# A change to a kernel

A Trainium2 kernel in raw Bass. Each change is traced through the code before it is run; then its result is given, and at the end why.

## The inputs

From the reference program:

~~~python
kernel_name = 'mk_adj_ffn_d2_adj_r2_054f98'
~~~

The reference program's inputs, by name, type and shape:

~~~text
x: float32 [64, 128, 128]
adj: int32 [64, 128, 128]
L0_gnn_W: float32 [128, 128]
L0_gnn_a: float32 [256]
L0_ffn_router_w1: float32 [128, 64]
L0_ffn_router_b1: float32 [64]
L0_ffn_router_w2: float32 [64, 6]
L0_ffn_router_b2: float32 [6]
L0_ffn_expert_w1: float32 [6, 128, 128]
L0_ffn_expert_b1: float32 [6, 128]
L0_ffn_expert_w2: float32 [6, 128, 128]
L0_ffn_expert_b2: float32 [6, 128]
L0_ffn_expert_w3: float32 [6, 128, 128]
L0_ffn_expert_b3: float32 [6, 128]
L1_gnn_W: float32 [128, 128]
L1_gnn_a: float32 [256, 1]
L1_ffn_Wr: float32 [128, 8]
L1_ffn_br: float32 [8]
L1_ffn_W1: float32 [8, 128, 256]
L1_ffn_b1: float32 [8, 256]
L1_ffn_W2: float32 [8, 256, 128]
L1_ffn_b2: float32 [8, 128]
L1_ffn_gamma: float32 [128]
L1_ffn_beta: float32 [128]
~~~

## The kernel

This version passes the check below. Parts that the changes do not touch are left out, as marked.

~~~python
import concourse.bass as bass
from concourse import mybir
F32 = mybir.dt.float32
F32R = mybir.dt.float32r
BF16 = mybir.dt.bfloat16
I32 = mybir.dt.int32
U32 = mybir.dt.uint32
ALU = mybir.AluOpType
ACT = mybir.ActivationFunctionType
AX = mybir.AxisListType.X
P = 128
NG = 64
GG = 4
N = NG // GG
GW = GG * P
E0 = 6
RH = 64
E1 = 8
# ... lines 19 to 25 left out
CAPACITY = float(-(-NG * P * 5 // (4 * E1)))
# ... lines 27 to 33 left out
LEAD = {"norm0": 3, "attn0": 2, "route": 1, "experts": 0, "attn1": -1, "pool": -2}
# ... lines 35 to 45 left out
def norm_stage(nc, name):
# ... lines 47 to 55 left out
    st["shift"] = nc.alloc_sbuf_tensor(name + "_shift", [P, GG], F32)
    st["shift0"] = nc.alloc_sbuf_tensor(name + "_shift0", [P, GG], F32)
    st["rstd_ready"] = nc.alloc_semaphore(name + "_rstd_ready")
    st["shift_step"] = nc.alloc_semaphore(name + "_shift_step")
# ... lines 60 to 62 left out
def norm_measure(st, v, src, g, moments_used):
    for t in range(GG):
        last = v.bn_stats(st["stats"][:, t, :], src(t))
# ... lines 66 to 70 left out
        last = v.bn_aggr(st["mv"][:, t, :], st["stats"][:, t, :])
# ... lines 72 to 78 left out
def norm_shift(st, p, minus_one, g):
    p.wait_ge(st["rstd_ready"], g + 1)
    p.tensor_tensor(st["shift0"][:, :], st["mv"][:, :, 0], st["rstd"][:, :], ALU.mult).then_inc(st["shift_step"], 1)
    p.wait_ge(st["shift_step"], 2 * g + 1)
    p.tensor_tensor(st["shift"][:, :], st["shift0"][:, :], minus_one[:, :], ALU.mult)\
        .then_inc(st["shift_step"], 1)
def norm_apply_act(st, a, dst, src, g):
    a.wait_ge(st["shift_step"], 2 * g + 2)
    for t in range(GG):
        last = a.activation(dst(t), src(t), ACT.Identity, bias=st["shift"][:, t:t + 1],
                            scale=st["rstd"][:, t:t + 1])
    last.then_inc(st["xn_ready"], 1)
def norm_apply(st, v, dst, src, g):
    v.wait_ge(st["rstd_ready"], g + 1)
    for t in range(GG):
        last = v.tensor_scalar(dst(t), src(t), st["mv"][:, t, 0:1], st["rstd"][:, t:t + 1],
                               ALU.subtract, ALU.mult)
    last.then_inc(st["xn_ready"], 1)
def attn_stage(nc, name, bank, parts):
# ... lines 98 to 100 left out
    def sem(what):
        return nc.alloc_semaphore(name + "_" + what)
    st["norm"] = norm_stage(nc, name)
    st["bank"] = bank
# ... lines 105 to 112 left out
    st["src"] = sb("src", P, BF16)
# ... lines 114 to 145 left out
def part_of(st, q):
    return st["src"][:, :].rearrange("p (w t k) -> p t w k", w=2, t=GG)[:, :, :, q]
def attn_pe_transpose_x(st, pe, ident, src, g, source_ready, value):
    pe.wait_ge(source_ready, value)
    need(pe, st["y_ready"], g)
    for t in range(GG):
        last = pe.transpose(st["bank"][:, t * P:(t + 1) * P], src[:, t * P:(t + 1) * P], ident[:, :])
# ... lines 153 to 156 left out
        last = pe.matmul(st["part"](t)[:, 0:WIDE], st["xT"][:, t * P:(t + 1) * P], st["wc"][:, :],
                         start=True, stop=True, skip_group_check=True)
    last.then_inc(st["wh_done"], 1)
def attn_pe_rows(st, pe, identb, g):
    pe.wait_ge(st["split_step"], 4 * g + 4)
    pe.transpose(st["bank"].bitcast(BF16)[:, 0:P], st["src"][:, :], identb[:, :]).then_inc(st["rows_done"], 1)
def attn_pe_scores(st, pe, identb, mask, spread, g):
    pe.wait_ge(st["rows_ready"], g + 1)
    pe.matmul(st["bank"][:, :], identb[:, :], mask[:, cols(g)], start=True, stop=False, skip_group_check=True)
    pe.matmul(st["bank"][:, :], st["rows"][:, :], spread[:, 0, :, :].rearrange("p t d -> p (t d)"), start=False,
              stop=False, skip_group_check=True)
    for t in range(GG):
        last = pe.matmul(st["bank"][:, t * P:(t + 1) * P], spread[:, 1, t, :], st["rows"][:, :], start=False,
                         stop=True, skip_group_check=True)
    last.then_inc(st["z_done"], 1)
def attn_pe_transpose_probs(st, pe, ident, g):
    pe.wait_ge(st["pr_ready"], g + 1)
    for t in range(GG):
        last = pe.transpose(st["bank"][:, t * P:(t + 1) * P], st["pr"][:, t * P:(t + 1) * P], ident[:, :])
# ... lines 176 to 180 left out
        last = pe.matmul(st["part"](t)[:, 0:P + 1], st["prT"][:, s], st["wh"][:, t, 0:P + 1],
                         start=True, stop=True, skip_group_check=True)
    last.then_inc(st["agg_done"], 1)
def attn_act_xT(st, a, g):
    a.wait_ge(st["xT_done"], g + 1)
    need(a, st["wh_done"], g)
    a.activation(st["xT"][:, :], st["bank"][:, :], ACT.Copy).then_inc(st["xT_ready"], 1)
def attn_act_rows(st, a, g):
    a.wait_ge(st["rows_done"], g + 1)
    need(a, st["z_done"], g)
    a.activation(st["rows"][:, :], st["bank"].bitcast(BF16)[:, 0:P], ACT.Copy).then_inc(st["rows_ready"], 1)
def attn_act_z(st, a, g):
    a.wait_ge(st["z_done"], g + 1)
    need(a, st["elu_ready"], g)
    a.activation(st["lk"][:, :], st["bank"][:, :], ACT.Copy).then_inc(st["z_ready"], 1)
def attn_act_exp(st, a, g):
# ... lines 197 to 199 left out
    for t in range(GG):
        s = slice(t * P, (t + 1) * P)
        last = a.activation(st["pr"][:, s], st["lk"][:, s], ACT.Exp, bias=st["nm"][:, t:t + 1])
    last.then_inc(st["pr_ready"], 1)
def attn_act_prT(st, a, g):
    a.wait_ge(st["prT_done"], g + 1)
    need(a, st["x_ready"], g)
    a.activation(st["prT"][:, :], st["bank"][:, :], ACT.Copy).then_inc(st["prT_ready"], 1)
def attn_act_elu(st, a, g):
    a.wait_ge(st["y_ready"], g + 1)
    a.activation(st["lk"][:, :], st["y"][:, :], ACT.Exp).then_inc(st["yexp_ready"], 1)
    a.wait_ge(st["yexp_ready"], g + 1)
    a.activation(st["lk"][:, :], st["lk"][:, :], ACT.Relu, bias=1.0, scale=-1.0).then_inc(st["yneg_ready"], 1)
def attn_dve_wh(st, v, g):
# ... lines 214 to 217 left out
    v.tensor_tensor(st["wh"][:, :, 1:P + 3], st["parts"][:, :, 0:WIDE],
                    st["norm"]["rstd"][:, :].unsqueeze(2).broadcast_to([P, GG, WIDE]), ALU.mult)\
        .then_inc(st["wh_ready"], 1)
def attn_dve_max(st, v, g):
    v.wait_ge(st["z_ready"], g + 1)
    v.scalar_tensor_tensor(st["lk"][:, :], st["lk"][:, :], SLOPE, st["lk"][:, :], ALU.mult, ALU.max)\
# ... lines 224 to 226 left out
    v.tensor_reduce(st["nm"][:, :], tiles(st["lk"][:, :]), AX, ALU.max, negate=True).then_inc(st["nm_ready"], 1)
def attn_dve_y(st, v, g):
    v.wait_ge(st["agg_done"], g + 1)
    v.reciprocal(st["rsum"][:, :], st["parts"][:, :, 0]).then_inc(st["rsum_ready"], 1)
    v.wait_ge(st["rsum_ready"], g + 1)
    v.tensor_tensor(tiles(st["y"][:, :]), st["parts"][:, :, 1:P + 1], per_tile(st["rsum"][:, :]), ALU.mult)\
        .then_inc(st["y_ready"], 1)
def attn_dve_elu(st, v, g):
    v.wait_ge(st["yneg_ready"], g + 1)
    v.scalar_tensor_tensor(st["prT"][:, :], st["lk"][:, :], -1.0, st["y"][:, :], ALU.mult, ALU.max)\
        .then_inc(st["elu_ready"], 1)
def attn_pool_split(st, p, zero, g):
    p.wait_ge(st["wh_ready"], g + 1)
    need(p, st["rows_done"], g)
    p.tensor_tensor(part_of(st, 0), scores_of(st), zero[:, :, :], ALU.add).then_inc(st["split_step"], 1)
    p.wait_ge(st["split_step"], 4 * g + 1)
    p.tensor_tensor(st["rest"][:, :, :], scores_of(st), part_of(st, 0), ALU.subtract).then_inc(st["split_step"], 1)
    p.wait_ge(st["split_step"], 4 * g + 2)
    p.tensor_tensor(part_of(st, 1), st["rest"][:, :, :], zero[:, :, :], ALU.add).then_inc(st["split_step"], 1)
    p.wait_ge(st["split_step"], 4 * g + 3)
    p.tensor_tensor(part_of(st, 2), st["rest"][:, :, :], part_of(st, 1), ALU.subtract).then_inc(st["split_step"], 1)
def attn_pool_residual(st, p, x, src, const_ready, g):
    settle(p, const_ready)
    p.wait_ge(st["elu_ready"], g + 1)
    p.tensor_tensor(x[:, cols(g)], src, st["prT"][:, :], ALU.add).then_inc(st["x_ready"], 1)
def build(nc, A, out):
    def sb(name, shape, dt=F32):
        return nc.alloc_sbuf_tensor(name, shape, dt)
    def sem(name):
        return nc.alloc_semaphore(name)
    bank = [nc.alloc_psum_tensor("bank%d" % b, [P, GW], F32)[:, :] for b in range(4)]
    wide = nc.alloc_psum_tensor("wide", [P, 4 * GW], F32)
    bank += [wide[:, b * GW:(b + 1) * GW] for b in range(4)]
    b_h2, b_h1, b_out, b_pool, b_at0, b_parts, b_at1, b_misc = bank
# ... lines 261 to 263 left out
    x = sb("x", [P, NG * P])
    shift3 = sb("shift3", [P, NG])
    rstd3 = sb("rstd3", [P, NG])
    xnT3 = sb("xnT3", [P, NG * P])
    xin = sb("xin", [P, 2, GW])
    xe = sb("xe", [P, 2, GW])
    mask = sb("mask", [P, NG * P], BF16)
    adj_in = sb("adj_in", [P, 2, GW], I32)
    ident = sb("ident", [P, P])
    identb = sb("identb", [P, P], BF16)
    ones = sb("ones", [P, P])
# ... lines 275 to 280 left out
    zero = sb("zero", [P, GG, 2])
    at0 = attn_stage(nc, "at0", b_at0, at0_parts)
    at1 = attn_stage(nc, "at1", b_at1, at1_parts)
    rn = norm_stage(nc, "route")
    pn = norm_stage(nc, "pool")
    r_xn = sb("r_xn", [P, GW])
    p_xn = sb("p_xn", [P, GW])
# ... lines 288 to 328 left out
    W2 = sb("W2", [P, E1, FF])
    msum = sb("msum", [P, NG])
    wr = sb("wr", [P, E1])
    br = sb("br", [NG, E1])
    gamma = sb("gamma", [P, P])
    beta = sb("beta", [P, P])
    hd = sb("hd", [NG, 12, E1])
    top8 = sb("top8", [NG, 8])
    top8i = sb("top8i", [NG, 8], U32)
    pairs = sb("pairs", [NG, 4])
    diag = sb("diag", [NG, 4, NG])
    gw = sb("gw", [P, 2 * NG])
    gidx = sb("gidx", [P, 2 * NG], I32)
    fn = norm_stage(nc, "final")
    brsrc = sb("brsrc", [E1 * FC + E1, P])
    brpart = sb("brpart", [E1 * FC + E1, 3, P], BF16)
    brrest = sb("brrest", [E1 * FC + E1, P])
    b1row = sb("b1row", [P, E1, FC * P], BF16)
    b2row = sb("b2row", [P, E1, P], BF16)
# ... lines 348 to 350 left out
    br_dram = nc.dram_tensor("br_scratch", (3, (E1 * FC + E1) * P), BF16).ap()
    hid = [at0["lk"], at0["pr"], p_xn, w2[:, 0:GG, :].rearrange("p a d -> p (a d)")]
    up_bank = [bank[0], bank[1], bank[4], bank[5]]
    down_bank = [[bank[2], bank[3]], [bank[6], bank[7]]]
# ... lines 355 to 400 left out
    p_xnT_done = sem("p_xnT_done")
    xnT3_ready = sem("xnT3_ready")
    res_normed = sem("res_normed")
    head_pe = sem("head_pe")
    head_act = sem("head_act")
    head_dve = sem("head_dve")
    head_diag = sem("head_diag")
    gw_ready = sem("gw_ready")
# ... lines 409 to 426 left out
    def rounds(eng, body):
        for i in range(-3, 3):
            body(i, i)
        with eng.Fori(3, N - 4, 2) as i:
            body(i, 3)
            body(i + 1, 4)
        for i in range(N - 3, N + 2):
            body(i, i)
    def chosen(engine, first, count):
        return nc.values_load_multi_w_load_instructions(
            gidx[0:1, bass.ds(first * 2, 2 * count)], engines=(engine,), min_val=0, max_val=E1 - 1,
            skip_runtime_bounds_check_because="clamped to these bounds where gidx is written")[1]
    def live(stage, i0, shift=0):
        return 0 <= i0 + LEAD[stage] + shift < N
    def last(i0):
        return i0 == N - 1 - LEAD["pool"]
    def newest(i, i0, stage):
        lead = LEAD[stage] + 1
        if isinstance(i, int):
            return max(0, min(i + lead, N))
        return i + lead
    with nc.Block() as block:
        @block.sync
        def _(sp):
            xg = A["x"].rearrange("(g t) p d -> g p t d", t=GG)
            ag = A["adj"].rearrange("(g t) p d -> g p t d", t=GG)
            def load_late():
# ... lines 454 to 456 left out
                sp.dma_start(brsrc[0:E1 * FC, :], A["L1_ffn_b1"].rearrange("e (c p) -> (e c) p", c=FC)).then_inc(late_loaded, 16)
                sp.dma_start(brsrc[E1 * FC:, :], A["L1_ffn_b2"]).then_inc(late_loaded, 16)
                sp.dma_start(wr[:, :], A["L1_ffn_Wr"]).then_inc(late_loaded, 16)
                sp.dma_start(br[:, :], A["L1_ffn_br"].partition_broadcast(NG)).then_inc(late_loaded, 16)
# ... lines 461 to 499 left out
            def body(i, i0):
                if i0 >= 2 - LEAD["norm0"] and live("norm0", i0):
                    load(i + 3, (i0 + 1) % 2)
                if live("route", i0):
# ... lines 504 to 509 left out
            cut = E1 * FC * P
# ... lines 511 to 523 left out
            with sp.Fori(2, N - 1, 2) as g:
# ... lines 525 to 527 left out
        def _(p):
            p.memset(b3[:, :], 0.0).then_inc(b3_zero, 1)
            p.memset(ident[:, :], 0.0).then_inc(const_step, 1)
# ... lines 531 to 533 left out
            for m in (ident, identb):
# ... lines 535 to 541 left out
            p.memset(ones[:, :], 1.0).then_inc(const_ready, 1)
            p.memset(zero[:, :, :], 0.0)
            p.memset(at0["wh"][:, :, 0:1], 1.0).then_inc(ones_ready, 1)
            p.memset(at1["wh"][:, :, 0:1], 1.0).then_inc(ones_ready, 1)
            p.memset(at0["src"][:, :], 0.0).then_inc(spread_step, 1)
            p.memset(at1["src"][:, :], 0.0).then_inc(spread_step, 1)
            p.memset(spread[:, :, :, :], 0.0).then_inc(spread_step, 1)
            for q in range(3):
                p.wait_ge(spread_step, 3 + q)
                p.affine_select(out=spread[:, :, :, :].rearrange("p w t d -> p (w t) d"),
                                in_=spread[:, :, :, :].rearrange("p w t d -> p (w t) d"),
                                compare_op=ALU.not_equal, fill=1.0, base=-q,
                                pattern=[[-16, 2 * GG], [0, P]], channel_multiplier=1).then_inc(spread_step, 1)
            def later_constants():
                p.memset(level[:, :, :], JUST_BELOW).then_inc(const_step, 1)
                p.memset(tilemark[:, :, :], 0.0).then_inc(const_step, 1)
                p.memset(wgt[:, :, :], 0.0).then_inc(const_step, 1)
                p.wait_ge(const_step, 6)
                p.affine_select(out=level[:, :, :], in_=level[:, :, :], compare_op=ALU.is_gt, fill=0.0, base=0,
                                pattern=[[1, E0], [-1, E0]], channel_multiplier=0).then_inc(level_ready, 1)
# ... lines 562 to 567 stand in the diff
            def body(i, i0):
                if live("attn0", i0):
# ... lines 570 to 578 stand in the diff
                    norm_root(pn, p, eps, minus_half, g, pn["xn_ready"])
                    norm_shift(pn, p, minus_one, g)
                    p.tensor_copy(rstd3[:, bass.ds(g * GG, GG)], pn["rstd"][:, :])
                    p.wait_ge(pn["shift_step"], 2 * g + 2)
                    p.tensor_copy(shift3[:, bass.ds(g * GG, GG)], pn["shift"][:, :])
                if live("norm0", i0):
# ... lines 585 to 592 stand in the diff
                if g0 > 1:
                    finish(g - 2, par)
                if g0 > 0:
                    norm_root(fn, p, eps, minus_half, g - 1, fn["xn_ready"])
                    norm_shift(fn, p, minus_one, g - 1)
                need(p, fin_ready, g - 1)
                p.tensor_tensor(tiles(xb[par][:, :]), tiles(x[:, cols(g)]),
                                beta[:, :].unsqueeze(1).broadcast_to([P, GG, P]), ALU.add).then_inc(xb_ready, 1)
            def finish(g, par):
                p.wait_ge(fn["xn_ready"], g + 1)
                p.tensor_tensor(tiles(sm[par][:, :]), tiles(sm[par][:, :]),
                                gamma[:, :].unsqueeze(1).broadcast_to([P, GG, P]), ALU.mult)\
                    .then_inc(scaled_ready, 1)
            for g in range(4):
                group(g, g, g % 2)
            with p.Fori(4, N - 1, 2) as g:
                group(g, 4, 0)
                group(g + 1, 5, 1)
            finish(N - 2, 0)
            norm_root(fn, p, eps, minus_half, N - 1, fn["xn_ready"])
            finish(N - 1, 1)
        @block.scalar
        def _(a):
            with nc.allow_non_contiguous_dma(reason="bias columns, once"):
# ... lines 617 to 633 left out
            def relu2(n, e):
                a.wait_ge(l2_done, n + 1)
                need(a, h2w_ready, n - 1)
                a.activation(h2[:, e % 2, :], b_h2[:, :], ACT.Relu, bias=b2[:, e:e + 1]).then_inc(h2_ready, 1)
            def relu1(n, e):
                a.wait_ge(l1_done, n + 1)
                a.activation(h1[:, e % 2, :], b_h1[:, :], ACT.Relu, bias=b1[:, e:e + 1]).then_inc(h1_ready, 1)
            def x_tile(g):
                return lambda t: x[:, bass.ds(g * GW + t * P, P)]
            def buf_tile(buf):
                return lambda t: buf[:, t * P:(t + 1) * P]
            def pooled(g):
                a.wait_ge(p_xnT_done, g + 1)
                for t in range(GG):
                    m = bass.ds(g * GG + t, 1)
                    last = a.activation(xnT3[:, bass.ds(g * GW + t * P, P)], b_pool[:, t * P:(t + 1) * P],
                                        ACT.Copy, accum_out=msum[:, m])
                last.then_inc(xnT3_ready, 1)
            def body(i, i0):
                run = live("experts", i0)
                if i0 == -LEAD["route"]:
                    a.wait_ge(small_loaded, SMALL)
                    a.wait_ge(split_step, 5)
                attn0, attn1, route, pool = (live(k, i0) for k in ("attn0", "attn1", "route", "pool"))
                n = i * E0
                if live("attn1", i0, -1):
# ... lines 660 to 663 left out
                if attn0:
                    attn_act_rows(at0, a, i + 2)
                if route:
# ... lines 667 to 669 left out
                    a.activation(xnTh[:, (i0 + 1) % 2, :], b_misc[:, :], ACT.Copy).then_inc(xnTh_ready, 1)
                if run:
                    relu2(n + 1, 1)
                if live("attn1", i0, -1):
                    attn_act_elu(at1, a, i - 2)
                if attn0:
# ... lines 676 to 678 left out
                if attn1:
# ... lines 680 to 682 left out
                if route:
# ... lines 684 to 686 left out
                    a.activation(rh[0:RH, :], b_misc[0:RH, :], ACT.Relu, bias=rb1[:, :]).then_inc(rh_ready, 1)
                if run:
                    relu1(n + 3, 3)
                if attn0:
                    attn_act_exp(at0, a, i + 2)
                if route:
                    a.wait_ge(route_step, ROUTE * (i + 1) + 2)
                    a.activation(pe0[:, :, :], lgd[:, :, :], ACT.Exp).then_inc(pe0_ready, 1)
                if run:
                    relu2(n + 3, 3)
                if attn0:
                    attn_act_prT(at0, a, i + 2)
                if run:
                    relu1(n + 4, 4)
                if attn1:
                    attn_act_rows(at1, a, i - 1)
# ... lines 703 to 709 stand in the diff
                    relu2(n + 4, 4)
                if attn0:
                    attn_act_elu(at0, a, i + 2)
                if run:
# ... lines 714 to 720 stand in the diff
                if run:
                    relu2(n + 5, 5)
                if live("experts", i0, 1):
# ... lines 724 to 739 stand in the diff
                a.activation(hid[t][:, :], up_bank[t][:, :], ACT.Gelu).then_inc(gelu_ready, 1)
            outg = out.rearrange("(g t) p d -> g p t d", t=GG)
            def store(g, par):
                settle(a, const_ready)
                a.wait_ge(fin_ready, g + 1)
                dst = outg[g] if isinstance(g, int) else outg[bass.ds(g, 1)].rearrange("a p t d -> p (a t) d")
                a.dma_start(dst, tiles(fin[par][:, :])).then_inc(stored[par], 16)
            def residual(g, par):
                need(a, sum_ready, g - 1)
                for q in range(GG):
                    m = bass.ds(g * GG + q, 1)
                    last = a.activation(res[par][:, q * P:(q + 1) * P], x_tile(g)(q), ACT.Identity,
                                        bias=shift3[:, m], scale=rstd3[:, m])
                last.then_inc(res_normed, 1)
            def group(g, g0, par):
                for t in range(GG):
# ... lines 756 to 758 left out
                    if t == 1 and g0 > 1:
                        norm_apply_act(fn, a, buf_tile(sm[par]), buf_tile(sm[par]), g - 2)
                    if t == 2 and g0 > 2:
# ... lines 762 to 764 left out
            with a.Fori(4, N - 1, 2) as g:
                group(g, 4, 0)
                group(g + 1, 5, 1)
            norm_apply_act(fn, a, buf_tile(sm[0]), buf_tile(sm[0]), N - 2)
            for g in range(N - 3, N):
                store(g, g % 2)
            for par in range(2):
                a.wait_ge(stored[par], 8 * N)
        @block.vector
        def _(v):
            for j, at in enumerate((at0, at1)):
                v.wait_ge(wT_done, j + 1)
                v.tensor_copy(at["wT"][:, :], at["bank"][:, 0:P]).then_inc(wT_ready, 1)
            for j, at in enumerate((at0, at1)):
                v.wait_ge(wa_done, 2)
                v.tensor_copy(at["w"][:, P:WIDE], b_misc[:, 2 * j:2 * j + 2]).then_inc(wa_ready, 1)
            for j, at in enumerate((at0, at1)):
                v.wait_ge(wc_done, j + 1)
                v.tensor_copy(at["wc"][:, :], at["bank"][:, 0:WIDE]).then_inc(wc_ready, 1)
            def split_w1():
# ... lines 785 to 790 left out
                v.tensor_tensor(w1l[:, :], raw, w1h[:, :].bitcast(F32), ALU.subtract).then_inc(split_step, 1)
                v.tensor_tensor(rw1l[:, :], h2[:, 0, 0:RH], rw1h[:, :].bitcast(F32), ALU.subtract)\
                    .then_inc(split_step, 1)
            def split_b3():
                v.wait_ge(small_loaded, SMALL)
                v.wait_ge(const_step, 7)
                v.wait_ge(level_ready, 1)
                v.tensor_reduce(rowtile[:, :], tilemark[:, :, :], AX, ALU.max).then_inc(split_step, 1)
                v.tensor_copy(b3h[:, :], b3[:, :]).then_inc(split_step, 1)
                v.wait_ge(split_step, 7)
                v.tensor_tensor(b3l[:, :], b3[:, :], b3h[:, :].bitcast(F32), ALU.subtract).then_inc(split_step, 1)
                v.wait_ge(split_step, 8)
                for t in range(GG):
                    v.tensor_scalar(b3x[0:64, t, :], b3h[0:64, :].bitcast(F32), rowtile[0:64, t:t + 1], None, ALU.mult)
                    v.tensor_scalar(b3x[64:KB, t, :], b3l[64:KB, :], rowtile[64:KB, t:t + 1], None, ALU.mult)\
                        .then_inc(split_step, 1)
            def x_tile(g):
                return lambda t: x[:, bass.ds(g * GW + t * P, P)]
            def buf_tile(buf):
                return lambda t: buf[:, t * P:(t + 1) * P]
            def make_mask(g, par):
                v.wait_ge(adj_loaded, 16 * g + 16)
                v.tensor_scalar(mask[:, cols(g)], adj_in[:, par, :], 0.0, MASKED, ALU.is_le, ALU.mult)\
                    .then_inc(mask_ready, 1)
            def weigh(n, g, e):
# ... lines 816 to 818 left out
                v.tensor_tensor(h2w[:, e % 2, :], h2[:, e % 2, :], wide_w[:, e, :], ALU.mult).then_inc(h2w_ready, 1)
            def route_first(g):
                base = ROUTE * g
                v.wait_ge(lg_done, g + 1)
                v.tensor_copy(lg[:, :, :], b_misc[:, 0:GG * E0].rearrange("p (t e) -> p t e", t=GG))\
                    .then_inc(lg_ready, 1)
                v.wait_ge(lg_ready, g + 1)
                v.tensor_reduce(lgmx[:, :], lg[:, :, :], AX, ALU.max).then_inc(route_step, 1)
                v.wait_ge(route_step, base + 1)
                v.tensor_tensor(lgd[:, :, :], lg[:, :, :], lgmx[:, :].unsqueeze(2).broadcast_to([P, GG, E0]),
                                ALU.subtract).then_inc(route_step, 1)
            def route_rank(g):
                base = ROUTE * g
                v.wait_ge(pe0_ready, g + 1)
                v.tensor_reduce(psum_[:, :], pe0[:, :, :], AX, ALU.add).then_inc(route_step, 1)
                v.wait_ge(route_step, base + 3)
                v.reciprocal(prc[:, :], psum_[:, :]).then_inc(route_step, 1)
                v.wait_ge(route_step, base + 4)
                v.tensor_tensor(prob[:, :, :], pe0[:, :, :], prc[:, :].unsqueeze(2).broadcast_to([P, GG, E0]),
                                ALU.mult).then_inc(route_step, 1)
                v.scalar_tensor_tensor(lifted[:, :, :], pe0[:, :, :], LIFT,
                                       prc[:, :].unsqueeze(2).broadcast_to([P, GG, E0]), ALU.mult, ALU.mult)\
                    .then_inc(route_step, 1)
                v.wait_ge(route_step, base + 5)
                v.tensor_tensor(pd[:, :, :], prob[:, :, :], prc[:, :].unsqueeze(2).broadcast_to([P, GG, E0]),
                                ALU.subtract).then_inc(route_step, 1)
# ... lines 845 to 847 left out
                v.tensor_tensor(over[:, :, :, :], other, mine, ALU.subtract).then_inc(route_step, 1)
# ... lines 849 to 853 left out
                v.tensor_reduce(rank[:, :], over[:, :, :, :].rearrange("p t a b -> p (t a) b"), AX, ALU.add)\
                    .then_inc(route_step, 1)
            def route_weights(g):
# ... lines 857 to 859 left out
                v.scalar_tensor_tensor(pqs[:, :, :].rearrange("p t e -> p (t e)"), rank[:, :], 2.0,
                                       pq[:, :, :].rearrange("p t e -> p (t e)"), ALU.is_lt, ALU.mult)\
                    .then_inc(route_step, 1)
                v.wait_ge(route_step, base + 11)
                v.tensor_reduce(qsum[:, :], pqs[:, :, :], AX, ALU.add).then_inc(route_step, 1)
                v.wait_ge(route_step, base + 12)
                v.reciprocal(qrc[:, :], qsum[:, :]).then_inc(route_step, 1)
                v.wait_ge(route_step, base + 13)
                need(v, wrow_done, g)
                for q in range(3):
                    last = v.tensor_tensor(wgt[:, q, 0:KW].rearrange("p (e t) -> p t e", t=GG), pqs[:, :, :],
                                           qrc[:, :].unsqueeze(2).broadcast_to([P, GG, E0]), ALU.mult)
                last.then_inc(route_step, 1)
            def weight_rows(g):
                v.wait_ge(wrow_done, g + 1)
                need(v, w_stored, 16 * g)
                need(v, wrow_high, g)
                need(v, wrow_low, g)
                v.tensor_copy(wrow[:, :], b_misc[0:KB, 0:P]).then_inc(wrow_ready, 1)
            def weight_low(g):
                v.wait_ge(wrow_high, g + 1)
                low = slice(32, 32 + KW)
                v.tensor_tensor(wrows[low, :], wrow[low, :], wrows[low, :].bitcast(F32), ALU.subtract)\
                    .then_inc(wrow_low, 1)
            def split_br():
# ... lines 885 to 887 left out
                v.tensor_tensor(brrest[:, :], brsrc[:, :], brpart[:, 0, :], ALU.subtract).then_inc(br_step, 1)
                v.wait_ge(br_step, 2)
                v.tensor_copy(brpart[:, 1, :], brrest[:, :]).then_inc(br_step, 1)
                v.wait_ge(br_step, 3)
                v.tensor_tensor(brpart[:, 2, :], brrest[:, :], brpart[:, 1, :], ALU.subtract).then_inc(br_step, 1)
            def measure(st, g, source_ready, value, src=None):
                settle(v, const_ready)
                v.wait_ge(source_ready, value)
                need(v, st["var_ready"], g)
                norm_measure(st, v, src or x_tile(g), g, st["xn_ready"] if st in (rn, pn) else st["rstd_ready"])
            def body(i, i0):
                run = live("experts", i0)
                n = i * E0
                attn0, attn1, route, pool = (live(k, i0) for k in ("attn0", "attn1", "route", "pool"))
                if attn0:
                    attn_dve_wh(at0, v, i + 2)
# ... lines 904 to 909 stand in the diff
                    attn_dve_y(at1, v, i - 2)
                if live("experts", i0, -1):
                    v.wait_ge(l3_done, i * E0)
                    need(v, at1["x_ready"], i - 2)
                    v.tensor_tensor(xe[:, (i0 + 1) % 2, :], b_out[:, :], x[:, cols(i - 1)], ALU.add)\
                        .then_inc(x_experts_ready, 1)
                if attn1:
                    measure(at1["norm"], i - 1, x_experts_ready, i, lambda t: xe[:, (i0 + 1) % 2, t * P:(t + 1) * P])
                if run:
                    weigh(n, i, 0)
                if route:
                    g = i + 1
                    par = (i0 + 1) % 2
                    v.wait_ge(xnTh_ready, g + 1)
                    v.tensor_tensor(xnTl[:, par, :], b_misc[:, :], xnTh[:, par, :].bitcast(F32),
                                    ALU.subtract).then_inc(xnTl_ready, 1)
                if run:
                    weigh(n + 1, i, 1)
                if live("attn1", i0, -1):
                    attn_dve_elu(at1, v, i - 2)
                    if last(i0):
                        v.wait_ge(at1["elu_ready"], N)
                        v.tensor_tensor(x[:, cols(N - 1)], xe[:, i0 % 2, :], at1["prT"][:, :], ALU.add)\
                            .then_inc(at1["x_ready"], 1)
                if attn0:
                    attn_dve_max(at0, v, i + 2)
                if live("norm0", i0):
                    measure(at0["norm"], i + 3, x_loaded, 16 * (i + 3) + 16)
                if run:
                    weigh(n + 2, i, 2)
                if attn1:
                    attn_dve_wh(at1, v, i - 1)
                if live("norm0", i0):
# ... lines 943 to 957 stand in the diff
                    attn_dve_y(at0, v, i + 2)
                if run:
# ... lines 960 to 965 stand in the diff
                    v.wait_ge(at0["elu_ready"], i + 3)
                    v.tensor_tensor(x[:, cols(i + 2)], x[:, cols(i + 2)], at0["prT"][:, :], ALU.add)\
                        .then_inc(at0["x_ready"], 1)
                if run:
                    weigh(n + 4, i, 4)
                if attn1:
# ... lines 972 to 978 stand in the diff
                if i0 == 2:
                    split_br()
            rounds(v, body)
            count = [0]
            def step(ins):
                count[0] += 1
                ins.then_inc(head_dve, 1)
# ... lines 986 to 1024 stand in the diff
                need(v, scaled_ready, g - 1)
                need(v, fin_ready, g - 1)
                for t in range(GG):
                    s = slice(t * P, (t + 1) * P)
                    last = v.scalar_tensor_tensor(sm[par][:, s], down_bank[par][t // 2][:, (t % 2) * 2 * P:(t % 2) * 2 * P + P],
                                                  gw[:, bass.ds(GG * g + t, 1)], res[par][:, s], ALU.mult, ALU.add)
                last.then_inc(mixed, 1)
                v.wait_ge(mixed, g + 1)
                for t in range(GG):
                    s = slice(t * P, (t + 1) * P)
                    last = v.scalar_tensor_tensor(sm[par][:, s], down_bank[par][t // 2][:, (t % 2) * 2 * P + P:(t % 2) * 2 * P + 2 * P],
                                                  gw[:, bass.ds(GG * g + t + NG, 1)], sm[par][:, s], ALU.mult, ALU.add)
                last.then_inc(sum_ready, 1)
                settle(v, const_ready)
                v.wait_ge(sum_ready, g + 1)
                norm_measure(fn, v, buf_tile(sm[par]), g, fn["xn_ready"])
# ... lines 1041 to 1045 left out
            def group(g, g0, par):
                if g0 > 0:
                    tail_sum(g - 1, 1 - par)
                if g0 > 1:
# ... lines 1050 to 1052 left out
            with v.Fori(4, N - 1, 2) as g:
                group(g, 4, 0)
                group(g + 1, 5, 1)
            tail_sum(N - 1, 1)
            finish(N - 2, 0)
            norm_apply(fn, v, buf_tile(sm[1]), buf_tile(sm[1]), N - 1)
            finish(N - 1, 1)
        @block.tensor
        def _(pe):
            pe.wait_ge(early_loaded, EARLY)
            pe.wait_ge(const_ready, 3)
            for at in (at0, at1):
                pe.transpose(at["bank"][:, 0:P], at["w"][:, 0:P], ident[:, :]).then_inc(wT_done, 1)
            pe.wait_ge(wT_ready, 2)
            for j, at in enumerate((at0, at1)):
                pe.matmul(b_misc[:, 2 * j:2 * j + 2], at["wT"][:, :], at["a"][:, :], start=True, stop=True)\
                    .then_inc(wa_done, 1)
            pe.wait_ge(wa_ready, 2)
            for at in (at0, at1):
                pe.matmul(at["bank"][:, 0:WIDE], centre[:, :], at["w"][:, :], start=True, stop=True).then_inc(wc_done, 1)
# ... lines 1073 to 1096 left out
            def weights_transpose(g):
                pe.wait_ge(route_step, ROUTE * (g + 1))
                pe.transpose(b_misc[0:KB, 0:P], wgt[:, :, :].rearrange("p r c -> p (r c)")[:, 0:KB], ident[:, :])\
                    .then_inc(wrow_done, 1)
            def route_transpose(i, i0):
                pe.wait_ge(rn["xn_ready"], i + 2)
                need(pe, wrow_ready, i + 1)
                for t in range(GG):
                    q = slice(t * P, (t + 1) * P)
                    last = pe.transpose(b_misc[:, q], r_xn[:, q], ident[:, :])
                last.then_inc(r_xnT_done, 1)
            def route_hidden(g, par):
                pe.wait_ge(xnTh_ready, g + 1)
                pe.wait_ge(xnTl_ready, g + 1)
                pe.matmul(b_misc[0:RH, :], rw1h[:, :], xnTh[:, par, :], start=True, stop=False)
                pe.matmul(b_misc[0:RH, :], rw1l[:, :], xnTh[:, par, :], start=False, stop=False)
                pe.matmul(b_misc[0:RH, :], rw1h[:, :], xnTl[:, par, :], start=False, stop=True)\
                    .then_inc(rh_done, 1)
            def route_logits(g):
                pe.wait_ge(rh_ready, g + 1)
                for t in range(GG):
                    last = pe.matmul(b_misc[:, t * E0:(t + 1) * E0], rh[:, t * P:(t + 1) * P], rw2[:, :],
                                     start=True, stop=True)
                last.then_inc(lg_done, 1)
            def pool_transpose(i, i0):
                g = i - 2
                pe.wait_ge(pn["xn_ready"], g + 1)
                need(pe, xnT3_ready, g)
                for t in range(GG):
                    q = slice(t * P, (t + 1) * P)
                    last = pe.transpose(b_pool[:, q], p_xn[:, q], ident[:, :])
                last.then_inc(p_xnT_done, 1)
            def body(i, i0):
                run = live("experts", i0)
                attn0, attn1, route, pool = (live(k, i0) for k in ("attn0", "attn1", "route", "pool"))
                par = i0 % 2
                n = i * E0
                if i0 == -LEAD["attn0"]:
                    pe.wait_ge(spread_step, 6)
                    pe.wait_ge(ones_ready, 2)
                if i0 == -LEAD["route"]:
# ... lines 1138 to 1143 left out
                if live("attn1", i0, -1):
                    need(pe, at0["wh_ready"], newest(i, i0, "attn0"))
                    attn_pe_aggregate(at1, pe, i - 2)
                if live("experts", i0, -1):
# ... lines 1148 to 1150 left out
                if attn0:
                    attn_pe_rows(at0, pe, identb, i + 2)
                if route:
# ... lines 1154 to 1156 left out
                if attn0:
# ... lines 1158 to 1162 left out
                if attn1:
                    attn_pe_transpose_x(at1, pe, ident, xe[:, (i0 + 1) % 2, :], i - 1, x_experts_ready, i)
                if run:
                    layer3(n, 0)
                if route:
# ... lines 1168 to 1171 left out
                if attn1:
                    need(pe, at1["y_ready"], newest(i - 1, i0 - 1, "attn1"))
# ... lines 1174 to 1176 left out
                if route:
                    route_logits(i + 1)
                if attn0:
                    attn_pe_transpose_probs(at0, pe, ident, i + 2)
# ... lines 1181 to 1183 left out
                if attn1:
# ... lines 1185 to 1187 left out
                if attn0:
                    need(pe, at1["wh_ready"], newest(i, i0, "attn1"))
# ... lines 1190 to 1193 left out
                if attn1:
# ... lines 1195 to 1199 left out
                if live("attn0", i0, 1):
                    attn_pe_transpose_x(at0, pe, ident, xin[:, (i0 + 1) % 2, :], i + 3, xin_loaded, 16 * (i + 3) + 16)
                if route:
                    weights_transpose(i + 1)
                if run:
                    layer2(n + 5, 5)
                if live("experts", i0, 1):
                    pe.wait_ge(xnTl_ready, i + 2)
                    layer1(n + 6, i + 1, 1 - par, 0)
                if run:
                    layer3(n + 4, 4)
                if live("attn0", i0, 1):
                    need(pe, at0["y_ready"], newest(i, i0, "attn0"))
                    attn_pe_project(at0, pe, i + 3)
                if attn1:
                    attn_pe_transpose_probs(at1, pe, ident, i - 1)
            rounds(pe, body)
# ... lines 1217 to 1229 stand in the diff
            def up(m, slot, g_even, experts):
                t = slot % GG
                need(pe, gelu_ready, m - 3)
                for j in range(2 * FC):
                    k, c = j // FC, j % FC
                    pe.matmul(up_bank[t][:, j * P:(j + 1) * P],
                              b1row[:, bass.ds(experts[k], 1), c * P:(c + 1) * P].rearrange("p a f -> p (a f)"),
                              onesb[:, :], start=(j == 0), stop=False, skip_group_check=True)
                pe.wait_ge(w1_loaded[slot], 16 * g_even + 32)
                for j in range(2 * FC):
                    k, c = j // FC, j % FC
                    last = pe.matmul(up_bank[t][:, j * P:(j + 1) * P], w1c[:, slot, k, c * P:(c + 1) * P],
                                     xnT3[:, bass.ds(m * P, P)], start=False, stop=True, skip_group_check=True)
                last.then_inc(up_done, 1)
            def down(m, gpar, t, experts):
                pe.wait_ge(gelu_ready, m + 1)
                for k in range(2):
                    at = (2 * (t % 2) + k) * P
                    pe.matmul(down_bank[gpar][t // 2][:, at:at + P], onesb[:, :],
                              b2row[:, bass.ds(experts[k], 1), :].rearrange("p a d -> p (a d)"),
                              start=True, stop=False, skip_group_check=True)
                    for c in range(FC):
                        j = FC * k + c
                        last = pe.matmul(down_bank[gpar][t // 2][:, at:at + P], hid[t][:, j * P:(j + 1) * P],
                                         W2[:, bass.ds(experts[k], 1), c * P:(c + 1) * P].rearrange("p a d -> p (a d)"),
                                         start=False, stop=(c == FC - 1), skip_group_check=True)
                last.then_inc(down_done, 1)
            def group(g, g0, gpar):
                g_even = g - gpar
                early = 2 if g0 > 0 else 0
                picked = chosen(mybir.EngineType.PE, GG * g - early, GG + early)
                pairs_of = [picked[2 * q:2 * q + 2] for q in range(GG + early)]
                for t in range(GG):
                    up(GG * g + t, GG * gpar + t, g_even, pairs_of[t + early])
                    if t < 2 and g0 > 0:
# ... lines 1265 to 1270 stand in the diff
                group(g, g, g % 2)
            with pe.Fori(4, N - 1, 2) as g:
                group(g, 4, 0)
                group(g + 1, 5, 1)
            picked = chosen(mybir.EngineType.PE, NG - 2, 2)
            down(NG - 2, 1, GG - 2, picked[0:2])
            down(NG - 1, 1, GG - 1, picked[2:4])
_INS = ["x", "adj", "L0_gnn_W", "L0_gnn_a", "L0_ffn_router_w1", "L0_ffn_router_b1", "L0_ffn_router_w2",
        "L0_ffn_router_b2", "L0_ffn_expert_w1", "L0_ffn_expert_b1", "L0_ffn_expert_w2", "L0_ffn_expert_b2",
        "L0_ffn_expert_w3", "L0_ffn_expert_b3", "L1_gnn_W", "L1_gnn_a", "L1_ffn_Wr", "L1_ffn_br",
        "L1_ffn_W1", "L1_ffn_b1", "L1_ffn_W2", "L1_ffn_b2", "L1_ffn_gamma", "L1_ffn_beta"]
def kernel(**inputs):
    import numpy as _np
    import concourse.bacc as _bacc
    from concourse.bass_utils import run_bass_kernel_spmd as _run
# ... lines 1286 to 1291 left out
    out = nc.dram_tensor("out_0", (NG, P, P), F32, kind="ExternalOutput").ap()
# ... lines 1293 to 1295 left out
~~~

## The check

Each version is built for the chip and then run in the instruction-level simulator with its race detector on. The run must end, and the outputs must be finite and agree with the reference within bounds. A version can fail by a data race, a semaphore race, a deadlock, NaN or inf, wrong values, a read of memory that it has not written, or a refusal by the build. The simulator fills memory that was never written with NaN and refuses most reads of bytes that still belong to an earlier tile.

## Change 1, to the kernel above

~~~diff
--- before.py
+++ after.py
@@ -562,6 +562,7 @@
                 p.affine_select(out=tilemark[:, :, :], in_=tilemark[:, :, :], compare_op=ALU.not_equal, fill=1.0,
                                 base=0, pattern=[[-1, GG], [-GG, P // GG]], channel_multiplier=1)\
                     .then_inc(const_step, 1)
+            def rows_of_zeros():
                 p.memset(onesb[:, :], 1.0).then_inc(brow_zero, 1)
                 p.memset(b1row[:, :, :], 0.0).then_inc(brow_zero, 1)
                 p.memset(b2row[:, :, :], 0.0).then_inc(brow_zero, 1)
@@ -570,9 +571,11 @@
                     attn_pool_split(at0, p, zero, i + 2)
                 if live("attn1", i0):
                     norm_root(at1["norm"], p, eps, minus_half, i - 1, at1["wh_ready"])
+                if i0 == N:
+                    attn_pool_split(at1, p, zero, N - 1)
                 if live("attn1", i0, -1) and not last(i0):
                     attn_pool_residual(at1, p, x, xe[:, i0 % 2, :], const_ready, i - 2)
-                if live("attn1", i0):
+                if live("attn1", i0) and i0 != N:
                     attn_pool_split(at1, p, zero, i - 1)
                 if live("pool", i0):
                     g = i - 2
@@ -585,8 +588,10 @@
                     norm_root(at0["norm"], p, eps, minus_half, i + 3, at0["wh_ready"])
                 if live("route", i0, 1):
                     norm_root(rn, p, eps, minus_half, i + 2, rn["xn_ready"])
-                if i0 == -LEAD["attn0"]:
+                if i0 == -LEAD["norm0"]:
                     later_constants()
+                if i0 == N:
+                    rows_of_zeros()
             rounds(p, body)
             p.wait_ge(late_loaded, LATE)
             def group(g, g0, par):
@@ -703,7 +708,7 @@
                 if route:
                     a.wait_ge(route_step, ROUTE * (i + 1) + 7)
                     a.activation(pq[:, :, :], pd[:, :, :], ACT.Exp).then_inc(pq_ready, 1)
-                if pool and not last(i0):
+                if pool and i0 < N:
                     need(a, p_xnT_done, i - 2)
                     norm_apply_act(pn, a, buf_tile(p_xn), x_tile(i - 2), i - 2)
                 if run:
@@ -714,7 +719,7 @@
                     relu1(n + 5, 5)
                 if attn1:
                     attn_act_z(at1, a, i - 1)
-                if pool:
+                if pool and i0 < N:
                     pooled(i - 2)
                 if live("attn0", i0, 1):
                     attn_act_xT(at0, a, i + 3)
@@ -724,16 +729,19 @@
                     relu1(n + 6, 0)
                 if attn1:
                     attn_act_exp(at1, a, i - 1)
+                if pool and i0 >= N:
+                    pooled(i - 2)
                 if route:
                     g = i + 1
                     a.wait_ge(wrow_ready, g + 1)
                     need(a, l2_done, (g - 1) * E0 + 3)
                     a.activation(wrows[:, :], wrow[:, :], ACT.Copy).then_inc(wrow_high, 1)
             rounds(a, body)
-            for at, dst, src in ((3, hd[:, 3, :], hd[:, 1, :]), (12, hd[:, 8, :], hd[:, 7, :]),
-                                 (19, hd[:, 11, 0:2], hd[:, 10, 0:2])):
+            for at, dst, src in ((2, hd[:, 3, :], hd[:, 0, :]), (10, hd[:, 8, :], hd[:, 6, :])):
                 a.wait_ge(head_dve, at)
-                a.activation(dst, src, ACT.Exp).then_inc(head_act, 1)
+                a.activation(dst, src, ACT.Exp, bias=hd[:, 2, 0:1]).then_inc(head_act, 1)
+            a.wait_ge(head_dve, 17)
+            a.activation(hd[:, 11, 0:2], hd[:, 10, 0:2], ACT.Exp).then_inc(head_act, 1)
             def gelus(m, t):
                 a.wait_ge(up_done, m + 1)
                 need(a, down_done, m - 3)
@@ -904,6 +912,8 @@
                 if route:
                     need(v, r_xnT_done, i + 1)
                     norm_apply(rn, v, buf_tile(r_xn), x_tile(i + 1), i + 1)
+                if i0 == -LEAD["route"]:
+                    split_b3()
                 if live("route", i0, -1):
                     weight_low(i)
                 if live("attn1", i0, -1):
@@ -943,15 +953,13 @@
                     make_mask(i + 3, (i0 + 1) % 2)
                 if pool:
                     measure(pn, i - 2, at1["x_ready"], i - 1)
-                    if last(i0):
-                        v.wait_ge(p_xnT_done, N - 1)
-                        norm_apply(pn, v, buf_tile(p_xn), x_tile(N - 1), N - 1)
+                    if i0 >= N:
+                        v.wait_ge(p_xnT_done, i - 2)
+                        norm_apply(pn, v, buf_tile(p_xn), x_tile(i - 2), i - 2)
                 if i0 == -LEAD["norm0"]:
                     split_w1()
                 if route:
                     route_first(i + 1)
-                if i0 == -LEAD["route"]:
-                    split_b3()
                 if route:
                     route_rank(i + 1)
                 if attn0:
@@ -960,6 +968,8 @@
                     weigh(n + 3, i, 3)
                 if route:
                     route_weights(i + 1)
+                if i0 == -LEAD["route"]:
+                    weight_rows(i + 1)
                 if attn0:
                     attn_dve_elu(at0, v, i + 2)
                     settle(v, const_ready)
@@ -972,7 +982,7 @@
                     attn_dve_max(at1, v, i - 1)
                 if live("route", i0, 1):
                     measure(rn, i + 2, at0["x_ready"], i + 3)
-                if route:
+                if route and i0 != -LEAD["route"]:
                     weight_rows(i + 1)
                 if run:
                     weigh(n + 5, i, 5)
@@ -986,39 +996,41 @@
                 v.wait_ge(head_dve, count[0])
             def h(j, w=E1):
                 return hd[:, j, 0:w]
-            def softmax(src, e, j):
-                step(v.tensor_reduce(h(j, 1), src, AX, ALU.max))
-                step(v.tensor_scalar(e, src, h(j, 1), None, ALU.subtract))
+            def minus_max(src, j):
+                step(v.tensor_reduce(h(j, 1), src, AX, ALU.max, negate=True))
             def softmax_end(e, dst, j, nth):
                 v.wait_ge(head_act, nth)
                 step(v.tensor_reduce(h(j, 1), e, AX, ALU.add))
                 step(v.reciprocal(h(j, 1), h(j, 1)))
                 step(v.tensor_scalar(dst, e, h(j, 1), None, ALU.mult))
+            def spread_pairs(first):
+                for q in range(first, first + 2):
+                    v.tensor_scalar(diag[:, q, :], ident[0:NG, 0:NG], pairs[:, q:q + 1], None, ALU.mult)\
+                        .then_inc(head_diag, 1)
             v.wait_ge(late_loaded, LATE)
             v.wait_ge(head_pe, 1)
             step(v.scalar_tensor_tensor(h(0), b_misc[0:NG, 0:E1], 1.0 / P, br[:, :], ALU.mult, ALU.add))
-            softmax(h(0), h(1), 2)
+            minus_max(h(0), 2)
             softmax_end(h(3), h(4), 2, 1)
             v.wait_ge(head_pe, 2)
-            step(v.tensor_scalar(h(5), b_misc[0:NG, 0:E1], float(P), None, ALU.mult))
-            step(v.reciprocal(h(5), h(5)))
-            step(v.tensor_scalar(h(5), h(5), CAPACITY, 1.0, ALU.mult, ALU.min))
+            step(v.reciprocal(h(5), b_misc[0:NG, 0:E1]))
+            step(v.tensor_scalar(h(5), h(5), CAPACITY / P, 1.0, ALU.mult, ALU.min))
             step(v.tensor_tensor(h(6), h(4), h(5), ALU.mult))
-            softmax(h(6), h(7), 2)
+            minus_max(h(6), 2)
             softmax_end(h(8), h(9), 2, 2)
             step(v.max(top8[:, :], h(9)))
             step(v.max_index(top8i[:, :], top8[:, :], h(9)))
             step(v.tensor_copy(pairs[:, 2:4], top8i[:, 0:2]))
             step(v.tensor_scalar(h(10, 2), top8[:, 0:2], top8[:, 0:1], None, ALU.subtract))
-            softmax_end(h(11, 2), pairs[:, 0:2], 2, 3)
-            for q in range(4):
-                v.tensor_scalar(diag[:, q, :], ident[0:NG, 0:NG], pairs[:, q:q + 1], None, ALU.mult)\
-                    .then_inc(head_diag, 1)
+            spread_pairs(2)
             v.wait_ge(head_pe, 3)
             v.tensor_scalar(gidx[:, 0:2 * NG].rearrange("p (m k) -> p k m", k=2),
-                            bank[0][:, 2 * NG:4 * NG].rearrange("p (k m) -> p k m", k=2),
+                            b_misc[:, 0:2 * NG].rearrange("p (k m) -> p k m", k=2),
                             float(E1 - 1), 0.0, ALU.min, ALU.max).then_inc(gidx_ready, 1)
-            v.tensor_copy(gw[:, :], bank[0][:, 0:2 * NG]).then_inc(gw_ready, 1)
+            softmax_end(h(11, 2), pairs[:, 0:2], 2, 3)
+            spread_pairs(0)
+            v.wait_ge(head_pe, 4)
+            v.tensor_copy(gw[:, :], b_at1[:, 0:2 * NG]).then_inc(gw_ready, 1)
             def tail_sum(g, par):
                 v.wait_ge(down_done, GG * g + GG)
                 v.wait_ge(res_normed, g + 1)
@@ -1217,13 +1229,15 @@
             pe.wait_ge(late_loaded, LATE)
             pe.wait_ge(xnT3_ready, N)
             pe.matmul(b_misc[0:NG, 0:E1], msum[:, :], wr[:, :], start=True, stop=True).then_inc(head_pe, 1)
-            pe.wait_ge(head_dve, 6)
+            pe.wait_ge(head_dve, 5)
             pe.matmul(b_misc[0:NG, 0:E1], ones[0:NG, 0:NG], hd[:, 4, :], start=True, stop=True)\
                 .then_inc(head_pe, 1)
+            pe.wait_ge(head_diag, 2)
+            pe.matmul(b_misc[:, 0:2 * NG], ones[0:NG, :], diag[:, 2:4, :].rearrange("p a b -> p (a b)"),
+                      start=True, stop=True).then_inc(head_pe, 1)
             pe.wait_ge(head_diag, 4)
-            pe.matmul(bank[0][:, 0:4 * NG], ones[0:NG, :], diag[:, :, :].rearrange("p a b -> p (a b)"),
+            pe.matmul(b_at1[:, 0:2 * NG], ones[0:NG, :], diag[:, 0:2, :].rearrange("p a b -> p (a b)"),
                       start=True, stop=True).then_inc(head_pe, 1)
-            pe.wait_ge(gw_ready, 1)
             pe.wait_ge(gidx_ready, 1)
             pe.wait_ge(brow_zero, 3)
             pe.wait_ge(brow_loaded, 32)
@@ -1265,6 +1279,8 @@
                         down(GG * g + t - 2, 1 - gpar, t + 2, pairs_of[t])
                     if t == 2:
                         need(pe, sum_ready, g - 1)
+                    if t == 2 and g0 == 0:
+                        pe.wait_ge(gw_ready, 1)
                     if t >= 2:
                         down(GG * g + t - 2, gpar, t - 2, pairs_of[t - 2 + early])
             for g in range(4):
~~~

### Trace

**Step 1. The hunks in order.**
- 562: Pool's constants are split. `rows_of_zeros()` takes the memsets of `onesb`, `b1row`, `b2row` (`brow_zero`, 3 increments).
- 570: Pool at `i0 == N` runs `attn_pool_split(at1, ..., N - 1)` before the residual of `i - 2`.
- 585: `later_constants()` moves from round -2 to -3. `rows_of_zeros()` runs in round N = 16.
- 703, 714, 724: Activation applies the pool norm only for `i0 < N`. `pooled` comes later in rounds 16 and 17.
- Activation's head exponentials now wait on `head_dve` 2, 10 and 17, the first two with bias `hd[:, 2, 0:1]`.
- 904, 943: `split_b3()` moves earlier. Vector applies the pool norm for rounds 16 and 17.
- 960, 972: `weight_rows(0)` moves ahead of the at0 elu in round -1.
- 986: Vector's head loses three steps. The pairs are spread in two halves, through `b_misc` and `b_at1`.
- 1217: PE's head waits on `head_dve` 5, then `head_diag` 2 and 4, and drops the early `gw_ready` wait.
- 1265: `gw_ready` is awaited at t == 2 of group 0.

**Step 2. Constants.** `later_constants` waits for `const_step` 6, which Pool itself raises with its earlier and its two or three new increments. The sequence is unchanged and only a round earlier. Vector's `split_b3` waits `const_step` 7 and `level_ready` 1, both from Pool in round -3. It also needs `split_step` 7: Activation's wait for 5 matches the end of `split_w1`, and the two instructions before the wait add 2. The later reader of the zero rows is PE, behind `pe.wait_ge(brow_zero, 3)`. The sync-queue lines that load those rows are left out, so no fault rests on them.

**Step 3. Split before residual in round 16.** The split of group 15 needs at1 `wh_ready` 16. Vector issues `attn_dve_wh(at1, v, 15)` before `measure(pn, 14, at1["x_ready"], 15)`, the wait that the delayed residual of group 14 serves. Vector's earlier need in that round is `x_ready` 14, from the residual of group 13 in round 15. PE's score path waits on `split_step` and not on that residual. There is no cycle, and `rest` and `src` keep their `split_step` and `rows_done` waits.

**Step 4. First weight rows.** Vector in round -1 waits for `wrow_done` 1 before the elu of at0 group 1. PE reaches `weights_transpose(0)` after `attn_pe_transpose_x(at0, ..., 2)`, which needs at0 `y_ready` 2. That comes from `attn_dve_y(at0, v, 1)`, still ahead of `weight_rows`. It also needs `xin_loaded` 48, for a slot that group 0 has left. Nothing printed on PE in between asks for the elu of group 1.

**Step 5. Pool norm in rounds 16 and 17.** Activation now applies groups 0 to 13, and Vector 14 and 15. `xn_ready` reaches 14 from Activation. Vector's measure of 14 asks for it through `moments_used`, so the two producers do not mix. `p_xn` is rewritten after `v.wait_ge(p_xnT_done, i - 2)`. In round 16 Activation does z and exp before `pooled(14)`. Vector's apply of 14 comes before its max of 15, so exp does not block the apply.

What did the removed Activation apply also order? It waited `shift_step` 2g+2, so `xn_ready` g+1 implied that Pool's `norm_shift` had read `mv`. Vector's `norm_apply` waits only `rstd_ready`. For group 14, Pool's `p.tensor_tensor(st["shift0"], st["mv"][:, :, 0], ...)` reads `mv` after `rstd_ready` 15. In round 17 Vector's `bn_aggr` for group 15 writes the same `mv`. Its visible waits are `x_ready` 16 (from Vector itself), `var_ready` 15, and `xn_ready` 15 (also its own). Activation's and PE's chain goes back only to Pool instructions issued before that shift. So this write-after-read appears unordered on the printed lines. The bodies of `norm_measure` and `norm_root` are partly left out, and a whole attention tail lies between the two accesses in time.

**Step 6. Head counts before the change.** `step` increments `head_dve` by one and waits for the running count. The old sequence was h0 = 1, max = 2, subtract = 3 (Activation waits 3). Sum, reciprocal and scale are 4, 5, 6 (PE waits 6). Three steps on h5 are 7, 8, 9, and the product is 10. Max and subtract are 11 and 12 (Activation waits 12). Then come 13, 14, 15, top8 16, index 17, copy 18 and difference 19 (Activation waits 19). Every old constant agrees.

**Step 7. Head counts after it.**
- h0 = 1.
- `minus_max(h(0), 2)` = 2; Activation waits 2, which agrees.
- `softmax_end(h(3), h(4), 2, 1)`: 3, 4, 5; PE waits 5, which agrees.
- `step(v.reciprocal(h(5), b_misc...))` = 6.
- `step(v.tensor_scalar(h(5), ..., CAPACITY / P, 1.0, ...))` = 7.
- `step(v.tensor_tensor(h(6), ...))` = 8.
- `minus_max(h(6), 2)` = 9.
- `softmax_end(h(8), h(9), 2, 2)` opens with `v.wait_ge(head_act, 2)`.

Activation's second entry is `(10, hd[:, 8, :], hd[:, 6, :])`: it waits `head_dve` 10 before the exp that raises `head_act` to 2. Vector raises 10 only with the sum after that wait. Can another instruction supply the tenth increment? `gidx`, `diag` and `gw` use `gidx_ready`, `head_diag` and `gw_ready`, and the old constants matched with `step` as the only source. The head hunk is contiguous, so no step is hidden inside it. Three steps were removed (two subtracts and one h5 scaling), so 12 should have become 9 and 19 should have become 16. The written 10 and 17 are each one too high.

Activation stands at `head_dve` 10 with the value 9, while Vector stands at `head_act` 2 with the value 1. PE then waits for `head_diag` 2 and the later groups cannot start.

**Step 8. Remaining head places.** The bias operand is [64, 1] in SBUF, which is legal. `reciprocal` reads one PSUM input, and Vector may read PSUM. The split matmuls write 128 fp32 columns, within one bank. `b_misc` is rewritten after `head_diag` 2, by which time Vector's read of it has completed through its `step`. The later `gw_ready` wait comes before group 0's first `down`.

**Step 9. Weighing.** Two faults remain. The `mv` overwrite in round 17 comes earlier in program order, but it rests on partly hidden helpers and on how the detector orders accesses. The head's cross wait holds on every schedule: Activation needs a tenth step that Vector issues only after Activation's second exp. The forecast is that the run stops in the head with Vector and Activation waiting on each other, a data race on the pool norm's `mv` being the second possibility.

Verdict before the run: it deadlocks (chance of passing: 2 in 100).

### Result

The version failed with a data race.

~~~text
RaceCondition: Single-core race (core 0)
WRITE(pool_mean_var) without proper synchronization with prior op READ(pool_mean_var) which is Pool instruction #356, but this WRITE is only synchronized with Pool instructions through #355.
Prior Instruction I-1187 :  PL TensorTensor wait:S[pool_rstd_ready]>=15 out=[dt.float32@pool_shift0_set:[[4, 128], [1, 4]]] in=[dt.float32@pool_mean_var_set:[[8, 128], [2, 4]], dt.float32@pool_rstd_set:[[4, 128], [1, 4]]] op=AluOpType.mult  update:S[pool_shift_step]++1
Current Instruction I-4249 : DVE BNStatsAggregate out=[dt.float32@pool_mean_var_set:[[8, 128], [1, 2]]] in=[dt.float32@pool_stats_set:[[24, 128], [1, 6]]] 
~~~

## Trying a fix

Step 5 found it: I-1187, Pool #356, reads pool_mean_var for group 14 (rstd_ready 15); I-4249 rewrites it, ordered only through #355. Vector's apply needs the shift_step wait that Activation's had. Step 7's head waits 10 and 17 must also become 9 and 16.

~~~diff
--- before.py
+++ after.py
@@ -738,8 +738,8 @@
                     a.activation(wrows[:, :], wrow[:, :], ACT.Copy).then_inc(wrow_high, 1)
             rounds(a, body)
-            for at, dst, src in ((2, hd[:, 3, :], hd[:, 0, :]), (10, hd[:, 8, :], hd[:, 6, :])):
+            for at, dst, src in ((2, hd[:, 3, :], hd[:, 0, :]), (9, hd[:, 8, :], hd[:, 6, :])):
                 a.wait_ge(head_dve, at)
                 a.activation(dst, src, ACT.Exp, bias=hd[:, 2, 0:1]).then_inc(head_act, 1)
-            a.wait_ge(head_dve, 17)
+            a.wait_ge(head_dve, 16)
             a.activation(hd[:, 11, 0:2], hd[:, 10, 0:2], ACT.Exp).then_inc(head_act, 1)
             def gelus(m, t):
@@ -956,4 +956,5 @@
                     if i0 >= N:
                         v.wait_ge(p_xnT_done, i - 2)
+                        v.wait_ge(pn["shift_step"], 2 * (i - 2) + 2)
                         norm_apply(pn, v, buf_tile(p_xn), x_tile(i - 2), i - 2)
                 if i0 == -LEAD["norm0"]:
~~~

Vector now waits for shift_step 30 before it applies group 14, so Pool's read of mv is complete before group 15 is aggregated. Pool's shift needs nothing that Vector issues after that wait, so no cycle arises. The head counts then meet at 9 and 16. The remaining risk is a fault hidden so far in the head, in the reused banks, or between the late brow_zero increments and the left-out sync lines. Chance of passing: 80 in 100.

The patched version passed the check.

The run confirms the added wait and head waits 9 and 16 together; neither was run alone, and the patched version was not run on a chip. The patch cures the race but orders more than needed: the overlap of Vector's apply with Pool's shift is lost, and group 15's wait protects no printed line.

## Why change 1 failed

The rule that decides the case is in the Trainium skill's architecture overview: engines run independently and only semaphores order them. Before the change, Activation's `norm_apply_act` waited `shift_step` 30 before it raised `xn_ready` to 15, and Vector's measure of group 15 waited for that through `moments_used`, whose wait stands in left-out lines. After the change Vector's `norm_apply` raises `xn_ready` to 15 itself, having waited only for `rstd_ready` 15, which Pool raises before its `norm_shift` reads `mv`.

The second fault is a cross wait: a count awaited by one engine must be reachable before the counting engine waits in turn for work that stands behind that engine's wait.

On a chip a late Pool read would take group 15's mean into `shift3` of group 14. Whether timing ever allows that is not run.

The trace in hindsight. Step 5 found the exact pair. Step 9 lost it by setting the hidden helpers and "how the detector orders accesses" against a finding that the printed lines already pointed to, and step 5 had softened it with "a whole attention tail lies between". Elapsed time orders nothing. `norm_shift`, `norm_apply` and `norm_apply_act` are printed in full.

Step 9 also ranked the faults by how certain each looked, where the order in which the run meets them decides. The unordered access lies in round 17, inside `rounds(v, body)`, and the stall lies in the head behind it, so the race is met first.

Step 7's deadlock stands by count. The run stopped earlier, so that stall itself is not run. The patched version does not have it.

To carry over. When a change moves the work that raises a guarding semaphore to another engine, list what the old engine had waited for: a semaphore that the overwriting engine now raises itself proves that a third engine has finished reading only if the overwriting engine has waited for that read. Such a gap counts as a race however much work lies between.
